# A change to a kernel

A Trainium2 kernel in raw Bass. Each change is traced through the code before it is run; then its result is given, and at the end why.

## The inputs

The reference program's inputs, by name, type and shape:

~~~text
x: float32 [8, 512, 512]
ctx_1024: float32 [8, 512, 512]
g_xattn: float32 [1]
g_ffn: float32 [1]
L0_xattn_Wq: float32 [1024, 512]
L0_xattn_bq: float32 [1024]
L0_xattn_Wk: float32 [1024, 512]
L0_xattn_bk: float32 [1024]
L0_xattn_Wv: float32 [1024, 512]
L0_xattn_bv: float32 [1024]
L0_xattn_Wo: float32 [512, 1024]
L0_ffn_w1: float32 [2048, 512]
L0_ffn_conv_w: float32 [2048, 1, 3]
L0_ffn_conv_b: float32 [2048]
L0_ffn_w2: float32 [512, 2048]
~~~

## The kernel

This version passes the check below. Parts that the changes do not touch are left out, as marked.

~~~python
from contextlib import ExitStack
import concourse.bass as bass
from concourse import mybir
P = 128
ALU = mybir.AluOpType
ACT = mybir.ActivationFunctionType
F32 = mybir.dt.float32
F32R = mybir.dt.float32r
BF16 = mybir.dt.bfloat16
AX_X = mybir.AxisListType.X
NB, S, D = 8, 512, 512
H, DK = 16, 64
HD = H * DK
F = 2048
DC = D // P
TC = S // P
NP = H // 2
FC = F // P
UP_AHEAD = 6
WP = 4
LN_EPS = 1e-5
QUANT_EPS = 1e-5
ROUND = 1.5 * 2.0**23
STAGES = 3
UNITS = 2 * H
TASKS = []
for _p in range(NP):
    TASKS.append((4 * _p, 1, "K", (_p + 1) % NP, (_p + 1) // NP))
    TASKS.append((4 * _p + 2, 1, "Q", (_p + 1) % NP, (_p + 1) // NP))
    TASKS.append((4 * _p + 3, 1, "V", (_p + 2) % NP, (_p + 2) // NP))
TASKS += [(27, 0, "X", 0, 1), (28, 0, "X", 1, 1), (29, 0, "X", 2, 1), (29, 1, "X", 3, 1)]
SPLIT_CTX = {24: (0, 1), 25: (2,), 26: (3,)}
TASKS.sort(key=lambda t: t[:2])
FIRST_TASKS = [t for t in TASKS if t[4] == 1]
NFIRST, NTASKS = len(FIRST_TASKS), len(TASKS)
class Batch:
    def __init__(self, b, first=False, last=False, two_ahead=True):
        self.b, self.first, self.last, self.two_ahead = b, first, last, two_ahead
    def upto(self, per_batch, n):
        return self.b * per_batch + n
def wait(eng, sem, value):
    if isinstance(value, int) and value <= 0:
        return
    eng.wait_ge(sem, value)
def wait_apart(eng, sem, value):
    eng.wait_ge(sem, value)
    eng.nop(nofuse=True)
def over_batches(eng, body):
    body(Batch(0, first=True))
    with eng.Fori(1, NB - 1) as b:
        body(Batch(b))
    body(Batch(NB - 1, last=True))
def attention_pass(nc, x, ctx_t, wq_t, wk_t, wv_t, bq, bk, bv, ident_dram, context_dram):
    with ExitStack() as stack:
        def sb(name, shape, dt):
            return stack.enter_context(nc.sbuf_tensor(name, shape, dt))
        def sem(name):
            return stack.enter_context(nc.semaphore(name))
        scores = stack.enter_context(nc.psum_tensor("scores", [P, 2, 2, S], F32))
        turned = stack.enter_context(nc.psum_tensor("turned", [P, 2, TC, P], F32))
        proj = stack.enter_context(nc.psum_tensor("proj", [P, S], F32))
        out_acc = stack.enter_context(nc.psum_tensor("out_acc", [P, S], F32))
        weights = {}
        for name in ("v", "k", "q"):
            weights[name] = (sb(f"w{name}H", [P, DC, HD], F32R), sb(f"w{name}L", [P, DC, HD], F32R))
        xnH, xnL = sb("xnH", [P, DC, S], F32R), sb("xnL", [P, DC, S], F32R)
        ctH, ctL = sb("ctH", [P, DC, S], F32R), sb("ctL", [P, DC, S], F32R)
        x_sb = sb("x_sb", [P, TC, D], F32)
        ct_raw = sb("ct_raw", [P, 2, S], F32)
        qHL = sb("qHL", [P, 2, 2, S], F32R)
        kHH = sb("kHH", [P, 2, 2, S], F32R)
        kL = sb("kL", [P, 2, S], F32R)
        vHL = sb("vHL", [P, 2, TC, 4, 2, DK], F32R)
        probs = sb("probs", [P, 2, 2, S], F32)
        ptH, ptL = sb("ptH", [P, TC, S], F32R), sb("ptL", [P, TC, S], F32R)
        low_rows = sb("low_rows", [DK, S], F32)
        context = sb("context", [P, 2, S], F32)
        ident = sb("ident_sb", [P, P], F32)
        bq_sb, bk_sb, bq8 = sb("bq_sb", [P, NP], F32), sb("bk_sb", [P, NP], F32), sb("bq8", [P, NP], F32)
        bv_sb = sb("bv_sb", [DK, H], F32)
        stats, mean_var = sb("stats", [P, TC, 6], F32), sb("mean_var", [P, TC, 2], F32)
        var_eps, rstd, minus_half = sb("var_eps", [P, TC], F32), sb("rstd", [P, TC], F32), sb("minus_half", [P, TC], F32)
        neg_max, row_sum, inv_sum = sb("neg_max", [P, 2, 2], F32), sb("row_sum", [P, 2, 2], F32), sb("inv_sum", [P, 2, 2], F32)
        consts_in = sem("consts_in")
        half_set, bias_scaled = sem("half_set"), sem("bias_scaled")
        stage_in = [sem(f"stage_in{i}") for i in range(STAGES)]
        weight_high, weight_low = sem("weight_high"), sem("weight_low")
        x_in = sem("x_in")
        ct_in = [sem("ct_in0"), sem("ct_in1")]
        ct_high, ct_low = sem("ct_high"), sem("ct_low")
        stats_done, var_done, rstd_done, xn_done = sem("stats_done"), sem("var_done"), sem("rstd_done"), sem("xn_done")
        mean_done = sem("mean_done")
        task_done, task_high, task_low = sem("task_done"), sem("task_high"), sem("task_low")
        k_copied = [sem("k_copied0"), sem("k_copied1")]
        scores_done, max_done, exp_done = sem("scores_done"), sem("max_done"), sem("exp_done")
        inv_done, probs_done = sem("inv_done"), sem("probs_done")
        turned_done, pt_high, pt_low = sem("turned_done"), sem("pt_high"), sem("pt_low")
        pv_done, low_rows_done, context_done = sem("pv_done"), sem("low_rows_done"), sem("context_done")
        stored = [sem("stored0"), sem("stored1")]
        def stage(i):
            i %= STAGES
            return (probs[:, i] if i < 2 else context[:]).rearrange("p a s -> p (a s)")
        order = [(w, c) for w in ("v", "k", "q") for c in range(DC)]
        arrived = {"v": DC, "k": 2 * DC, "q": 3 * DC}
        w_dram = {"q": wq_t, "k": wk_t, "v": wv_t}
        w_scale = {"q": float(DK) ** -0.5, "k": 1.0, "v": 1.0}
        def scores_first(u):
            return u % 4 == 2
        def max_first(u):
            return u % 4 == 1
        def task_count(bt, n):
            return bt.upto(NTASKS, NFIRST + n + 1)
        def tasks_of(bt, u, part):
            return [(n, t[2], t[3], t[4]) for n, t in enumerate(TASKS)
                    if t[0] == u and t[1] == part and not (bt.last and t[4])]
        def done_tasks(bt, kind, which):
            for n, t in enumerate(TASKS):
                if t[2:4] == (kind, which):
                    if t[4] == 0:
                        return task_count(bt, n)
                    if bt.first:
                        return FIRST_TASKS.index(t) + 1
                    return bt.upto(NTASKS, NFIRST + n + 1 - NTASKS)
        def pt_tile(pt, u, q):
            t = 2 * (u % 2) + q
            return pt[:, :, t * P:(t + 1) * P]
        def v_part(which, part):
            t = 2 * (which % 2)
            return vHL[:, which // 2 % 2, t:t + 2, :, part, :]
        def free_v(eng, bt, which, ahead):
            if bt is not None:
                wait(eng, pv_done, bt.upto(H, ahead * H + 4 * (which // 2) - 4))
        def free_pair(eng, bt, which, ahead):
            if bt is not None:
                wait(eng, scores_done, bt.upto(UNITS, ahead * UNITS + 4 * (which - 1)))
        block = stack.enter_context(nc.Block())
        @block.sync
        def _(sp):
            sp.dma_start(x_sb[:], x[0].rearrange("(t p) d -> p t d", p=P)).then_inc(x_in, 16)
            sp.dma_start(ident[:], ident_dram).then_inc(consts_in, 16)
            sp.dma_start(bq_sb[:], bq).then_inc(consts_in, 16)
            sp.dma_start(bk_sb[:], bk).then_inc(consts_in, 16)
            sp.dma_start(bv_sb[:], bv).then_inc(consts_in, 16)
            for i, (w, c) in enumerate(order):
                wait(sp, weight_low, i + 1 - STAGES)
                sp.dma_start(stage(i), w_dram[w][c * P:(c + 1) * P, :]).then_inc(stage_in[i % STAGES], 16)
                if i < 2:
                    sp.dma_start(ct_raw[:, i], ctx_t[0, i * P:(i + 1) * P, :]).then_inc(ct_in[i], 16)
            for c in (2, 3):
                wait(sp, ct_low, c - 1)
                sp.dma_start(ct_raw[:, c % 2], ctx_t[0, c * P:(c + 1) * P, :]).then_inc(ct_in[c % 2], 16)
            def copy_k(bt, count, pair, ahead):
                sp.wait_ge(task_high, count)
                a = pair % 2
                sp.dma_start(kHH[64:128, a, 0].bitcast(F32), kHH[0:64, a, 0].bitcast(F32)).then_inc(k_copied[a], 16)
                sp.dma_start(kHH[0:64, a, 1].bitcast(F32), kHH[64:128, a, 1].bitcast(F32)).then_inc(k_copied[a], 16)
            copy_k(None, [t[2] for t in FIRST_TASKS].index("K") + 1, 0, 0)
            def body(bt):
                for u in range(UNITS):
                    if not bt.last:
                        if u == 2:
                            sp.wait_ge(task_done, done_tasks(bt, "X", TC - 1))
                            sp.dma_start(x_sb[:], x[bt.b + 1].rearrange("(t p) d -> p t d", p=P)).then_inc(x_in, 16)
                        if u in (4, 5):
                            sp.wait_ge(ct_low, bt.upto(DC, u - 1))
                            sp.dma_start(ct_raw[:, u % 2], ctx_t[bt.b + 1, (u - 4) * P:(u - 3) * P, :]).then_inc(ct_in[u % 2], 16)
                        if u == 25:
                            for c in (2, 3):
                                sp.wait_ge(ct_low, bt.upto(DC, DC + c - 1))
                                sp.dma_start(ct_raw[:, c % 2], ctx_t[bt.b + 1, c * P:(c + 1) * P, :]).then_inc(ct_in[c % 2], 16)
                    for n, kind, which, ahead in tasks_of(bt, u, 0) + tasks_of(bt, u, 1):
                        if kind == "K":
                            copy_k(bt, task_count(bt, n), which, ahead)
                    if u % 4 == 1 and not (bt.first and u == 1):
                        store(bt, u // 4 - 1)
                if bt.last:
                    store(bt, NP - 1)
            def store(bt, pair):
                sp.wait_ge(context_done, bt.upto(H, 2 * pair + 2))
                row = bt.b * NP + pair
                sp.dma_start(context_dram[row], context[:, pair % 2]).then_inc(stored[pair % 2], 16)
# ... lines 182 to 185 left out
        def _(pool):
            pool.memset(minus_half[:], -0.5).then_inc(half_set, 1)
            pool.wait_ge(half_set, 1)
            def inverse_deviation(n):
                pool.wait_ge(var_done, n + 1)
                pool.tensor_tensor(rstd[:], var_eps[:], minus_half[:], ALU.pow).then_inc(rstd_done, 1)
            def context_low(base, c):
                pool.wait_ge(ct_high, base + c + 1)
                pool.tensor_tensor(ctL[:, c], ct_raw[:, c % 2], ctH[:, c].bitcast(F32), ALU.subtract).then_inc(ct_low, 1)
            def normalise(bt, u):
                for q in range(2):
                    if q == 0:
                        wait_apart(pool, inv_done, bt.upto(UNITS, u + 1))
                    tile = probs[:, u % 2, q]
                    pool.tensor_scalar(tile, tile, inv_sum[:, u % 2, q:q + 1], 1.0, ALU.mult, ALU.mult).then_inc(probs_done, 1)
            inverse_deviation(0)
            for c in range(DC):
                context_low(0, c)
            def body(bt):
                for u in range(UNITS):
                    normalise(bt, u)
                    if not bt.last:
                        if u == 14:
                            inverse_deviation(bt.b + 1)
                        for c in SPLIT_CTX.get(u, ()):
                            context_low(bt.b * DC + DC, c)
            over_batches(pool, body)
        @block.scalar
        def _(act):
            def copy_scaled(out, in_, scale):
                return act.activation(out, in_, ACT.Copy, scale=scale)
            def context_high(base, c, count):
                act.wait_ge(ct_in[c % 2], base * 8 + 16 * (c // 2 + 1))
                if count is not None:
                    act.wait_ge(task_done, count)
                act.copy(ctH[:, c], ct_raw[:, c % 2]).then_inc(ct_high, 1)
            def high_part(bt, count, kind, which, ahead):
                act.wait_ge(task_done, count)
                if kind == "X":
                    dst = xnH[:, :, which * P:(which + 1) * P]
                    act.copy(dst, proj[:].rearrange("p (c q) -> p c q", c=DC)).then_inc(task_high, 1)
                elif kind == "V":
                    free_v(act, bt, which, ahead)
                    act.copy(v_part(which, 0), proj[:].rearrange("p (t h d) -> p t h d", t=2, h=4)).then_inc(task_high, 1)
                else:
                    free_pair(act, bt, which, ahead)
                    dst, bias = (qHL, bq8) if kind == "Q" else (kHH, bk_sb)
                    a = which % 2
                    act.activation(dst[0:64, a, 0], proj[0:64], ACT.Identity, bias=bias[0:64, which:which + 1])
                    act.activation(dst[64:128, a, 1], proj[64:128], ACT.Identity, bias=bias[64:128, which:which + 1]).then_inc(task_high, 1)
            act.wait_ge(consts_in, 64)
            act.mul(bq8[:], bq_sb[:], w_scale["q"]).then_inc(bias_scaled, 1)
            for c in (0, 1):
                context_high(0, c, None)
            for i, (w, c) in enumerate(order):
                act.wait_ge(stage_in[i % STAGES], 16 * (i // STAGES + 1))
                copy_scaled(weights[w][0][:, c], stage(i), w_scale[w]).then_inc(weight_high, 1)
            for c in (2, 3):
                context_high(0, c, None)
            act.wait_ge(bias_scaled, 1)
            for n, t in enumerate(FIRST_TASKS):
                high_part(None, n + 1, t[2], t[3], 0)
            def exponentials(bt, u):
                act.wait_ge(max_done, bt.upto(UNITS, u + 1))
                wait(act, turned_done, bt.upto(2 * UNITS, 2 * u - 2))
                wait(act, inv_done, bt.upto(UNITS, u - 1))
                for q in range(2):
                    act.activation(probs[:, u % 2, q], scores[:, u % 2, q], ACT.Exp, bias=neg_max[:, u % 2, q:q + 1],
                                   accum_out=row_sum[:, u % 2, q:q + 1]).then_inc(exp_done, 1)
            def turned_high(bt, u):
                for q in range(2):
                    act.wait_ge(turned_done, bt.upto(2 * UNITS, 2 * u + q + 1))
                    if u % 2 == 0 and q == 0:
                        wait(act, pv_done, bt.upto(H, u // 2))
                    act.copy(pt_tile(ptH, u, q), turned[:, q]).then_inc(pt_high, 1)
            def upper_rows(bt, h):
                act.wait_ge(pv_done, bt.upto(H, h + 1))
                wait(act, context_done, bt.upto(H, h))
                act.copy(low_rows[:], out_acc[64:128]).then_inc(low_rows_done, 1)
            exponentials(Batch(0), 0)
            def body(bt):
                for u in range(UNITS):
                    if u % 2 == 1 and not (bt.first and u == 1):
                        upper_rows(bt, u // 2 - 1)
                    for n, kind, which, ahead in tasks_of(bt, u, 0):
                        high_part(bt, task_count(bt, n), kind, which, ahead)
                    if not (bt.first and u == 0):
                        turned_high(bt, u - 1)
                    for n, kind, which, ahead in tasks_of(bt, u, 1):
                        high_part(bt, task_count(bt, n), kind, which, ahead)
                    if not (bt.last and u == UNITS - 1):
                        exponentials(bt, u + 1)
                    if u in SPLIT_CTX and not bt.last:
                        last_reader = next(n for n, t in enumerate(TASKS) if t[2:] == ("K", NP - 1, 0))
                        for c in SPLIT_CTX[u]:
                            context_high(bt.b * DC + DC, c, task_count(bt, last_reader))
                if bt.last:
                    turned_high(bt, UNITS - 1)
# ... lines 284 to 286 left out
        def _(dve):
            def layer_norm_stats(n):
                dve.wait_ge(x_in, n * 16 + 16)
                for t in range(TC):
                    ins = dve.bn_stats(stats[:, t], x_sb[:, t])
                ins.then_inc(stats_done, 1)
                wait_apart(dve, stats_done, n + 1)
                for t in range(TC):
                    ins = dve.bn_aggr(mean_var[:, t], stats[:, t])
                ins.then_inc(mean_done, 1)
                dve.wait_ge(mean_done, n + 1)
                dve.tensor_scalar(var_eps[:], mean_var[:, :, 1], LN_EPS, None, ALU.add).then_inc(var_done, 1)
            def layer_norm(n):
                dve.wait_ge(rstd_done, n + 1)
                for t in range(TC):
                    dve.tensor_scalar(x_sb[:, t], x_sb[:, t], mean_var[:, t, 0:1], rstd[:, t:t + 1],
                                      ALU.subtract, ALU.mult).then_inc(xn_done, 1)
            def low_part(bt, count, kind, which, ahead):
                dve.wait_ge(task_high, count)
                if kind == "X":
                    cols = slice(which * P, (which + 1) * P)
                    dve.tensor_tensor(xnL[:, :, cols], proj[:].rearrange("p (c q) -> p c q", c=DC), xnH[:, :, cols].bitcast(F32),
                                      ALU.subtract).then_inc(task_low, 1)
                elif kind == "V":
                    for t in range(2):
                        src = proj[:, t * 4 * DK:(t + 1) * 4 * DK].rearrange("p (h d) -> p h d", h=4)
                        ins = dve.tensor_tensor(v_part(which, 1)[:, t], src, v_part(which, 0)[:, t].bitcast(F32), ALU.subtract)
                    ins.then_inc(task_low, 1)
                else:
                    a, p = which % 2, slice(which, which + 1)
                    lo, hi = slice(0, 64), slice(64, 128)
                    src, bias = (qHL, bq8) if kind == "Q" else (kHH, bk_sb)
                    dst = (qHL[hi, a, 0], qHL[lo, a, 1]) if kind == "Q" else (kL[lo, a], kL[hi, a])
                    for head, rows in ((0, lo), (1, hi)):
                        ins = dve.scalar_tensor_tensor(dst[head], proj[rows], bias[rows, p], src[rows, a, head].bitcast(F32),
                                                       ALU.add, ALU.subtract)
                    ins.then_inc(task_low, 1)
            layer_norm_stats(0)
            for i, (w, c) in enumerate(order):
                dve.wait_ge(weight_high, i + 1)
                dve.scalar_tensor_tensor(weights[w][1][:, c], stage(i), w_scale[w],
                                         weights[w][0][:, c].bitcast(F32), ALU.mult, ALU.subtract).then_inc(weight_low, 1)
                if i == 0:
                    layer_norm(0)
            for n, t in enumerate(FIRST_TASKS):
                low_part(None, n + 1, t[2], t[3], 0)
            def row_max(bt, u):
                dve.wait_ge(scores_done, bt.upto(UNITS, u + 1))
                wait(dve, exp_done, bt.upto(2 * UNITS, 2 * u - 2))
                dve.tensor_reduce(neg_max[:, u % 2], scores[:, u % 2], AX_X, ALU.max, negate=True).then_inc(max_done, 1)
            def inverse_sum(bt, u):
                dve.wait_ge(exp_done, bt.upto(2 * UNITS, 2 * u + 2))
                wait(dve, probs_done, bt.upto(2 * UNITS, 2 * u - 2))
                dve.reciprocal(inv_sum[:, u % 2], row_sum[:, u % 2]).then_inc(inv_done, 1)
            def turned_low(bt, u):
                for q in range(2):
                    dve.wait_ge(pt_high, bt.upto(2 * UNITS, 2 * u + q + 1))
                    dve.tensor_tensor(pt_tile(ptL, u, q), turned[:, q], pt_tile(ptH, u, q).bitcast(F32), ALU.subtract).then_inc(pt_low, 1)
            def add_context(bt, h):
                dve.wait_ge(low_rows_done, bt.upto(H, h + 1))
                if h % 2 == 0:
                    wait(dve, stored[h // 2 % 2], bt.upto(16 * NP // 2, 16 * (h // 4)))
                rows = slice(64 * (h % 2), 64 * (h % 2) + 64)
                dve.scalar_tensor_tensor(context[rows, h // 2 % 2], out_acc[0:64], bv_sb[:, h % H:h % H + 1], low_rows[:],
                                         ALU.add, ALU.add).then_inc(context_done, 1)
            row_max(Batch(0), 0)
            def body(bt):
                for u in range(UNITS):
                    inverse_sum(bt, u)
                    for n, kind, which, ahead in tasks_of(bt, u, 0):
                        low_part(bt, task_count(bt, n), kind, which, ahead)
                    if max_first(u):
                        row_max(bt, u + 1)
                    if not (bt.first and u == 0):
                        turned_low(bt, u - 1)
                    if not max_first(u) and not (bt.last and u == UNITS - 1):
                        row_max(bt, u + 1)
                    for n, kind, which, ahead in tasks_of(bt, u, 1):
                        low_part(bt, task_count(bt, n), kind, which, ahead)
                    if u % 2 == 1 and not (bt.first and u == 1):
                        add_context(bt, u // 2 - 1)
                    if not bt.last and u == 10:
                        layer_norm_stats(bt.b + 1)
                    if not bt.last and u == 16:
                        layer_norm(bt.b + 1)
                if bt.last:
                    turned_low(bt, UNITS - 1)
                    add_context(bt, H - 1)
            over_batches(dve, body)
        @block.tensor
        def _(pe):
            def terms(high_low_a, high_low_b):
                (aH, aL), (bH, bL) = high_low_a, high_low_b
                return (aH, bH), (aL, bH), (aH, bL)
            def project(bt, count, kind, which, ahead, half=None):
                if half != 1:
                    wait(pe, task_high, count - 1)
                    wait(pe, task_low, count - 1)
                if kind == "X":
                    pe.wait_ge(xn_done, which + 1 if bt is None else bt.upto(TC, TC + which + 1))
                    for c in range(DC):
                        mm = pe.transpose(proj[:, c * P:(c + 1) * P], x_sb[:, which, c * P:(c + 1) * P], ident[:])
                elif kind == "V":
                    if ahead or bt is None:
                        pe.wait_ge(ct_low, DC if bt is None else bt.upto(DC, 2 * DC))
                    v = which // 2
                    for i in range(2):
                        t = 2 * (which % 2) + i
                        out = proj[:, i * 4 * DK:(i + 1) * 4 * DK]
                        n = 0
                        for c in range(DC):
                            for a, b in terms((ctH, ctL), weights["v"]):
                                mm = pe.matmul(out, a[:, c, t * P:(t + 1) * P], b[:, c, v * 4 * DK:(v + 1) * 4 * DK],
                                               start=(n == 0), stop=(n == 3 * DC - 1))
                                n += 1
                else:
                    chunks = range(DC) if half is None else range(half * DC // 2, (half + 1) * DC // 2)
                    n = 3 * chunks[0]
                    for c in chunks:
                        for a, b in terms(weights[kind.lower()], (xnH, xnL) if kind == "Q" else (ctH, ctL)):
                            mm = pe.matmul(proj[:], a[:, c, which * P:(which + 1) * P], b[:, c], start=(n == 0), stop=(n == 3 * DC - 1))
                            n += 1
                if half != 0:
                    mm.then_inc(task_done, 1)
            pe.wait_ge(consts_in, 64)
            for n, t in enumerate(FIRST_TASKS):
                if t[2] in "VKQ":
                    pe.wait_ge(weight_low, arrived[t[2].lower()])
                project(None, n + 1, t[2], t[3], 0)
            def score(bt, u):
                h = u // 2
                head, a = h % 2, h // 2 % 2
                wait(pe, exp_done, bt.upto(2 * UNITS, 2 * u - 2))
                if u % 4 == 0:
                    pe.wait_ge(task_low, task_upto(bt, "Q", h // 2))
                    pe.wait_ge(k_copied[a], bt.upto(32 * NP // 2, 32 * (h // 4 + 1)))
                rows = slice(64 * head, 64 * head + 64)
                for q in range(2):
                    cols = slice((2 * (u % 2) + q) * P, (2 * (u % 2) + q + 1) * P)
                    out = scores[:, u % 2, q]
                    pe.matmul(out, qHL[:, a, head, cols], kHH[:, a, head], start=True, stop=False)
                    mm = pe.matmul(out, qHL[rows, a, head, cols], kL[rows, a], start=False, stop=True)
                mm.then_inc(scores_done, 1)
            def task_upto(bt, kind, which):
                n = next(n for n, t in enumerate(TASKS) if t[2:4] == (kind, which % NP))
                return task_count(bt, n) if which == NP else done_tasks(bt, kind, which)
            def turn(bt, u):
                for q in range(2):
                    pe.wait_ge(probs_done, bt.upto(2 * UNITS, 2 * u + q + 1))
                    wait(pe, pt_high, bt.upto(2 * UNITS, 2 * u + q - 1))
                    wait(pe, pt_low, bt.upto(2 * UNITS, 2 * u + q - 1))
                    for c in range(TC):
                        mm = pe.transpose(turned[:, q, c], probs[:, u % 2, q, c * P:(c + 1) * P], ident[:])
                    mm.then_inc(turned_done, 1)
            def weigh(bt, h):
                pe.wait_ge(pt_high, bt.upto(2 * UNITS, 4 * h + 4))
                pe.wait_ge(pt_low, bt.upto(2 * UNITS, 4 * h + 4))
                if h % 4 == 0:
                    pe.wait_ge(task_low, done_tasks(bt, "V", 2 * (h // 4) + 1))
                wait(pe, context_done, bt.upto(H, h))
                for c in range(TC):
                    v = vHL[:, h // 4 % 2, c, h % 4].rearrange("p a d -> p (a d)")
                    pe.matmul(out_acc[:], v, ptH[:, c], start=(c == 0), stop=False)
                    mm = pe.matmul(out_acc[:], v, ptL[:, c], start=False, stop=(c == TC - 1))
                mm.then_inc(pv_done, 1)
            score(Batch(0, first=True), 0)
            def body(bt):
                for u in range(UNITS):
                    if u % 2 == 1 and not (bt.first and u == 1):
                        weigh(bt, u // 2 - 1)
                    if scores_first(u):
                        score(bt, u + 1)
                        for n, kind, which, ahead in tasks_of(bt, u, 1):
                            project(bt, task_count(bt, n), kind, which, ahead, 0)
                    if not (bt.first and u == 0):
                        turn(bt, u - 1)
                    for n, kind, which, ahead in tasks_of(bt, u, 0):
                        project(bt, task_count(bt, n), kind, which, ahead)
                    if not scores_first(u) and not (bt.last and u == UNITS - 1):
                        score(bt, u + 1)
                    for n, kind, which, ahead in tasks_of(bt, u, 1):
# ... lines 468 to 472 left out
def mlp_pass(nc, x, context_dram, wo_t, w1_t, w2_t, conv_w, conv_b, g_xattn, g_ffn, ident_dram, ident16_dram, out):
    with ExitStack() as stack:
        def sb(name, shape, dt):
            return stack.enter_context(nc.sbuf_tensor(name, shape, dt))
        def sem(name):
            return stack.enter_context(nc.semaphore(name))
        down_acc = stack.enter_context(nc.psum_tensor("down_acc", [P, TC, D], F32))
        wo_acc = stack.enter_context(nc.psum_tensor("wo_acc", [P, D], F32))
        up_acc = stack.enter_context(nc.psum_tensor("up_acc", [P, 2, S], F32))
        misc = stack.enter_context(nc.psum_tensor("misc", [P, S], F32))
# ... lines 483 to 497 left out
        ident, ident16, ones = sb("ident_m", [P, P], F32), sb("ident16_m", [P, P], BF16), sb("ones", [P, P], F32)
# ... lines 499 to 525 left out
        WO_AFTER = {UP_AHEAD + t + 1: t for t in range(1, TC)}
        ADD_AFTER = {UP_AHEAD + 1 + t: t for t in range(TC)}
        QUANTISE_AFTER = {UP_AHEAD + 2 + t: t for t in range(TC)}
        TURN_AFTER = {UP_AHEAD + 3 + t: t for t in range(TC)}
        SPLIT_AFTER = {11: (0, 1), 12: (2, 3), 13: (4, 5)}
        SPLIT_LAST = (6, 7)
        OUT_AT = FC - TC
# ... lines 533 to 535 left out
        def over_batches2(eng, body):
            body(Batch(0, first=True), 0)
            with eng.Fori(0, (NB - 4) // 2) as two:
                body(Batch(two * 2 + 1), 1)
                body(Batch(two * 2 + 2), 0)
            body(Batch(NB - 3), 1)
            body(Batch(NB - 2, two_ahead=False), 0)
            body(Batch(NB - 1, last=True, two_ahead=False), 1)
        @block.sync
        def _(sp):
            def load_context(n, c):
                wait(sp, c_low, n * NP + c - 1)
                sp.dma_start(c_raw[:, c % 2], context_dram[n * NP + c]).then_inc(c_in[c % 2], 16)
            def load_x(n, par, t):
                rows = x[n].rearrange("(t p) d -> t p d", p=P)
                sp.dma_start(x1[:, par, t], rows[t]).then_inc(x_in[t], 16)
            w1_stage = stage.rearrange("p (c f) -> p c f", c=DC)
            w2_stage = stage.rearrange("p (c d) -> p c d", c=FC)
            sp.dma_start(gates[:, 0:1], g_xattn).then_inc(consts_in, 16)
            sp.dma_start(gates[:, 1:2], g_ffn).then_inc(consts_in, 16)
            for c in range(WP):
                sp.dma_start(w1_stage[:, c], w1_t[c * P:(c + 1) * P, :]).then_inc(w_in[c], 16)
            sp.dma_start(ident[:], ident_dram).then_inc(consts_in, 16)
            sp.dma_start(ident16[:], ident16_dram).then_inc(consts_in, 16)
            sp.dma_start(taps[:], conv_w).then_inc(consts_in, 16)
# ... lines 561 to 576 left out
            def body(bt, par):
                if bt.two_ahead:
                    for c in range(NP):
                        load_context(bt.b + 2, c)
                for t in range(TC):
                    sp.wait_ge(out_done, bt.upto(TC, t + 1))
                    rows = out[bt.b].rearrange("(t p) d -> t p d", p=P)
                    sp.dma_start(rows[t], act_out[:, OUT_AT + t]).then_inc(stored[t], 16)
                    if bt.two_ahead:
                        load_x(bt.b + 2, par, t)
# ... lines 587 to 595 left out
            def context_low(n, c):
                pool.wait_ge(c_high, n * NP + c + 1)
                pool.tensor_tensor(cL[:, c], c_raw[:, c % 2], cH[:, c].bitcast(F32), ALU.subtract).then_inc(c_low, 1)
            def inverse_deviation(n, t):
                pool.wait_ge(var_done, n * TC + t + 1)
                pool.tensor_tensor(rstd[:, t:t + 1], var_eps[:, t:t + 1], minus_half[:, t:t + 1], ALU.pow).then_inc(rstd_done, 1)
# ... lines 602 to 607 left out
            def add_left_tap(n, f):
                pool.wait_ge(products_done, n * FC + f + 1)
                pool.tensor_tensor(conv[:, f % 2], conv[:, f % 2], left_tap[:, f % 2], ALU.add).then_inc(left_added, 1)
# ... lines 611 to 633 left out
        def _(act):
            def magnitudes(i, c, junk):
                act.wait_ge(w_in[c], 16 * (i + 1))
                piece = slice(c * D * F // P // WP, (c + 1) * D * F // P // WP)
                junk = junk[:].rearrange("p c s -> p (c s)")
                act.activation(junk[:, piece], stage[:, piece], ACT.Abs, accum_out=abs_sum[:, i, c:c + 1]).then_inc(w_summed, 1)
# ... lines 640 to 643 left out
            act.wait_ge(wo_in, 16)
            act.copy(woH[:], wo_stage).then_inc(wo_high, 1)
            def context_high(n, c, count):
                act.wait_ge(c_in[c % 2], 64 * n + 16 * (c // 2 + 1))
                wait(act, wo_done, count)
                act.copy(cH[:, c], c_raw[:, c % 2]).then_inc(c_high, 1)
            def copy_xqT(n, par, t):
                act.wait_ge(xqT_turned, n * TC + t + 1)
                cols = misc[:].bitcast(BF16)[:, 0:D].rearrange("p (c q) -> p c q", c=DC)
                act.copy(xqT[:, par, :, t * P:(t + 1) * P], cols).then_inc(xqT_done, 1)
            def copy_up_scale(n):
                act.wait_ge(up_spread, n + 1)
                wait(act, hidden_done, n * FC)
                act.copy(up_scale[:], misc[:]).then_inc(up_scale_done, 1)
            for c in range(NP):
                context_high(0, c, 0)
# ... lines 660 to 667 left out
            def tap_products(n, f):
                act.wait_ge(hidden_done, n * FC + f + 1)
                act.activation(left_tap[:, f % 2], hidden[:, f % 2, 0:S], ACT.Copy, scale=taps[:, f, 0:1])
                wait(act, act_done, n * FC + f - 1)
                act.activation(conv[:, f % 2], hidden[:, f % 2, 1:S + 1], ACT.Identity, bias=conv_bias[:, f:f + 1],
                               scale=taps[:, f, 1:2]).then_inc(products_done, 1)
            def silu(n, f, first=False):
                act.wait_ge(conv_done, n * FC + f + 1)
                if first:
                    if f == 0:
                        act.wait_ge(w_free, 2)
                elif f < UP_AHEAD:
                    act.wait_ge(act_q_done, n * FC - FC + f + 1)
                elif f == UP_AHEAD:
                    act.wait_ge(act_q_done, n * FC)
                if f >= OUT_AT:
                    wait(act, stored[f - OUT_AT], n * 16)
                act.activation(act_out[:, f], conv[:, f % 2], ACT.Silu).then_inc(act_done, 1)
# ... lines 686 to 689 left out
            def body(bt, par):
# ... lines 691 to 711 left out
                wait(act, scaled_odd, bt.upto(FC // 2, 0))
                act.copy(down_quant[:], misc[:]).then_inc(down_quant_done, 1)
                if not bt.last:
                    for f in range(2, UP_AHEAD):
# ... lines 716 to 719 left out
        def _(dve):
            class Chain:
                def __init__(self, before):
                    self.before, self.n = before, 0
                def then(self, ins, apart=False):
                    self.n += 1
                    ins.then_inc(dve_step, 1)
                    (wait_apart if apart else wait)(dve, dve_step, self.before + self.n)
            def add_attention(chain, n, par, t):
                dve.wait_ge(wo_done, n * TC + t + 1)
                dve.wait_ge(x_in[t], (n + 1) * 16)
                dve.scalar_tensor_tensor(x1[:, par, t], wo_acc[:] if t == 0 else down_acc[:, t], tanh_gates[:, 0:1], x1[:, par, t], ALU.mult, ALU.add).then_inc(x1_done, 1)
                dve.wait_ge(x1_done, n * TC + t + 1)
                chain.then(dve.bn_stats(stats[:, t], x1[:, par, t]), apart=True)
                chain.then(dve.bn_aggr(mean_var[:, t], stats[:, t]))
                dve.tensor_scalar(var_eps[:, t:t + 1], mean_var[:, t, 1:2], LN_EPS, None, ALU.add).then_inc(var_done, 1)
            def quantise_tile(chain, n, par, t):
                dve.wait_ge(rstd_done, n * TC + t + 1)
# ... lines 738 to 744 left out
                wait(dve, xqT_turned, n * TC + t + 1 - TC)
                dve.tensor_scalar(xq[:, t], tile, ROUND, None, ALU.subtract).then_inc(xq_done, 1)
                if t == 0:
                    wait(dve, up_scale_done, n)
                ins = dve.tensor_scalar(up_diag_sb[:, t], ident[:], up_gain[:, col], None, ALU.mult)
                if t == TC - 1:
                    ins.then_inc(up_diag, 1)
            head = Chain(0)
            def quantise_weight(i, wq):
                dve.wait_ge(w_total, i + 1)
                head.then(dve.tensor_reduce(abs_total[:, i:i + 1], down_acc[:, 0, i * WP:(i + 1) * WP], AX_X, ALU.add))
                head.then(dve.tensor_scalar(w_mean[:, i:i + 1], abs_total[:, i:i + 1], 1.0 / (D * F), QUANT_EPS, ALU.mult, ALU.max))
                head.then(dve.reciprocal(w_inv[:, i:i + 1], w_mean[:, i:i + 1]))
                head.then(dve.tensor_scalar(stage, stage, w_inv[:, i:i + 1], ROUND, ALU.mult, ALU.add))
                wq = wq[:].rearrange("p c s -> p (c s)")
                dve.tensor_scalar(wq, stage, ROUND, 1.0, ALU.subtract, ALU.min).then_inc(w_free, 1)
                dve.wait_ge(w_free, i + 1)
                dve.tensor_scalar(wq, wq, -1.0, None, ALU.max).then_inc(w_ready, 1)
            quantise_weight(0, w1q)
            dve.wait_ge(consts_in, 96)
# ... lines 765 to 773 left out
            HEAD = head.n
            OWN, AHEAD = 6, 7 * TC
            def scale_hidden(n, f):
                dve.wait_ge(up_done, n * FC + f + 1)
                if f == 0:
                    dve.wait_ge(up_scale_done, n + 1)
                wait(dve, conv_done, n * FC + f - 1)
                dve.tensor_tensor(hidden[:, f % 2, 1:S + 1], up_acc[:, f % 2], up_scale[:], ALU.mult).then_inc(hidden_done, 1)
            def add_right_tap(n, f):
                dve.wait_ge(left_added, n * FC + f + 1)
                dve.scalar_tensor_tensor(conv[:, f % 2], hidden[:, f % 2, 2:S + 2], taps[:, f, 2:3], conv[:, f % 2],
                                         ALU.mult, ALU.add).then_inc(conv_done, 1)
# ... lines 786 to 789 left out
            def largest(slot, begin, end):
                return dve.tensor_reduce(act_max[:, slot], act_out[:, begin:end].rearrange("p f s -> p s f"), AX_X, ALU.max,
                                         apply_absolute_value=True)
            def body(bt, par):
# ... lines 794 to 821 left out
                for t in range(TC):
                    ins = dve.tensor_scalar(down_diag_sb[:, t], ident[:], down_inv[:, t:t + 1], None, ALU.mult)
                ins.then_inc(down_diag, 1)
                dve.tensor_scalar(out_gain[:], down_step[:], down_gain[:], None, ALU.mult)
                if not bt.last:
# ... lines 827 to 846 left out
        def _(pe):
            def wo_tile(n, t):
# ... lines 849 to 855 left out
                for c in range(NP):
                    for a, b in ((cH, woH), (cL, woH), (cH, woL)):
                        mm = pe.matmul(acc, a[:, c, t * P:(t + 1) * P], b[:, c], start=(i == 0), stop=(i == 3 * NP - 1))
                        i += 1
                mm.then_inc(wo_done, 1)
            def turn_xq(n, t):
                pe.wait_ge(xq_done, n * TC + t + 1)
                if t > 0:
                    pe.wait_ge(xqT_done, n * TC + t)
                else:
                    wait(pe, down_quant_done, n - 1)
                out = misc[:].bitcast(BF16)
                for c in range(DC):
                    mm = pe.transpose(out[:, c * P:(c + 1) * P], xq[:, t, c * P:(c + 1) * P], ident16[:])
                mm.then_inc(xqT_turned, 1)
            def spread_up_scale(n):
                pe.wait_ge(up_diag, n + 1)
                pe.wait_ge(xqT_done, n * TC + TC)
                pe.matmul(misc[:], ones[:], up_diag_sb[:].rearrange("p t k -> p (t k)"), start=True, stop=True).then_inc(up_spread, 1)
            def total_magnitude(i):
                pe.wait_ge(w_summed, (i + 1) * WP)
                pe.matmul(down_acc[:, 0, i * WP:(i + 1) * WP], ones[:], abs_sum[:, i], start=True, stop=True).then_inc(w_total, 1)
# ... lines 878 to 888 left out
            def up(n, par, f):
                wait(pe, hidden_done, n * FC + f - 1)
                for c in range(DC):
                    mm = pe.matmul(up_acc[:, f % 2], w1q[:, c, f * P:(f + 1) * P], xqT[:, par, c], start=(c == 0), stop=(c == DC - 1))
                mm.then_inc(up_done, 1)
            pe.wait_ge(w_ready, 1)
            for f in range(UP_AHEAD):
# ... lines 896 to 900 left out
            def down(bt, f):
                pe.wait_ge(act_q_done, bt.upto(FC, f + 1))
                if f == 0:
                    wait(pe, out_done, bt.upto(TC, 0))
                    if not bt.last:
                        pe.wait_ge(x1_done, bt.upto(TC, 2 * TC))
                for t in range(TC):
                    mm = pe.matmul(down_acc[:, t], act_q[:, f, t * P:(t + 1) * P], w2q[:, f], start=(f == 0), stop=(f == FC - 1))
                if f == FC - 1:
                    mm.then_inc(down_done, 1)
            def body(bt, par):
                for f in range(UP_AHEAD, FC):
# ... lines 913 to 924 left out
                for t in range(TC):
                    mm = pe.transpose(misc[:, t * P:(t + 1) * P], act_max[:, 0, t * P:(t + 1) * P], ident[:])
                mm.then_inc(max_turned, 1)
                if not bt.last:
                    up(bt.b + 1, 1 - par, 2)
# ... lines 930 to 940 left out
def gated_cross_attention_block(nc, x, ctx_t, wq_t, wk_t, wv_t, bq, bk, bv, wo_t, w1_t, w2_t, conv_w, conv_b,
                                g_xattn, g_ffn, ident, ident16, out):
    context_dram = nc.dram_tensor("context_dram", [NB * NP, P, S], F32).ap()
    attention_pass(nc, x, ctx_t, wq_t, wk_t, wv_t, bq, bk, bv, ident, context_dram)
    mlp_pass(nc, x, context_dram, wo_t, w1_t, w2_t, conv_w, conv_b, g_xattn, g_ffn, ident, ident16, out)
def kernel(x, ctx_1024, g_xattn, g_ffn, L0_xattn_Wq, L0_xattn_bq, L0_xattn_Wk, L0_xattn_bk, L0_xattn_Wv, L0_xattn_bv,
# ... lines 947 to 951 left out
    def turned(a, *axes):
        return np.ascontiguousarray(np.transpose(np.asarray(a), axes or None))
# ... lines 954 to 968 left out
    args = {name: nc.dram_tensor(f"in_{name}", a.shape, mybir.dt.from_np(a.dtype), kind="ExternalInput").ap()
            for name, a in arrays.items()}
    out = nc.dram_tensor("out_x", (NB, S, D), F32, kind="ExternalOutput").ap()
# ... lines 972 to 975 left out
~~~

## The check

Each version is built for the chip and then run in the instruction-level simulator with its race detector on. The run must end, and the outputs must be finite and agree with the reference within bounds. A version can fail by a data race, a semaphore race, a deadlock, NaN or inf, wrong values, a read of memory that it has not written, or a refusal by the build. The simulator fills memory that was never written with NaN and refuses most reads of bytes that still belong to an earlier tile.

## Change 1, to the kernel above

~~~diff
--- before.py
+++ after.py
@@ -33,6 +33,8 @@
 TASKS.sort(key=lambda t: t[:2])
 FIRST_TASKS = [t for t in TASKS if t[4] == 1]
 NFIRST, NTASKS = len(FIRST_TASKS), len(TASKS)
+assert [t[2:4] for t in FIRST_TASKS] == [("X", 0), ("V", 0), ("X", 1), ("K", 0), ("X", 2), ("X", 3), ("Q", 0), ("V", 1)]
+FIRST_AFTER = {3: (0,), 5: (1,), 7: (2,), 9: (3,), 10: (4,), 11: (5, 6, 7)}
 class Batch:
     def __init__(self, b, first=False, last=False, two_ahead=True):
         self.b, self.first, self.last, self.two_ahead = b, first, last, two_ahead
@@ -108,6 +110,8 @@
             return u % 4 == 2
         def max_first(u):
             return u % 4 == 1
+        def bank(bt, count):
+            return out_acc if bt is None and count % 2 == 0 else proj
         def task_count(bt, n):
             return bt.upto(NTASKS, NFIRST + n + 1)
         def tasks_of(bt, u, part):
@@ -144,11 +148,9 @@
             for i, (w, c) in enumerate(order):
                 wait(sp, weight_low, i + 1 - STAGES)
                 sp.dma_start(stage(i), w_dram[w][c * P:(c + 1) * P, :]).then_inc(stage_in[i % STAGES], 16)
-                if i < 2:
-                    sp.dma_start(ct_raw[:, i], ctx_t[0, i * P:(i + 1) * P, :]).then_inc(ct_in[i], 16)
-            for c in (2, 3):
-                wait(sp, ct_low, c - 1)
-                sp.dma_start(ct_raw[:, c % 2], ctx_t[0, c * P:(c + 1) * P, :]).then_inc(ct_in[c % 2], 16)
+                if i < DC:
+                    wait(sp, ct_low, i - 1)
+                    sp.dma_start(ct_raw[:, i % 2], ctx_t[0, i * P:(i + 1) * P, :]).then_inc(ct_in[i % 2], 16)
             def copy_k(bt, count, pair, ahead):
                 sp.wait_ge(task_high, count)
                 a = pair % 2
@@ -221,18 +223,19 @@
                 act.copy(ctH[:, c], ct_raw[:, c % 2]).then_inc(ct_high, 1)
             def high_part(bt, count, kind, which, ahead):
                 act.wait_ge(task_done, count)
+                acc = bank(bt, count)
                 if kind == "X":
                     dst = xnH[:, :, which * P:(which + 1) * P]
-                    act.copy(dst, proj[:].rearrange("p (c q) -> p c q", c=DC)).then_inc(task_high, 1)
+                    act.copy(dst, acc[:].rearrange("p (c q) -> p c q", c=DC)).then_inc(task_high, 1)
                 elif kind == "V":
                     free_v(act, bt, which, ahead)
-                    act.copy(v_part(which, 0), proj[:].rearrange("p (t h d) -> p t h d", t=2, h=4)).then_inc(task_high, 1)
+                    act.copy(v_part(which, 0), acc[:].rearrange("p (t h d) -> p t h d", t=2, h=4)).then_inc(task_high, 1)
                 else:
                     free_pair(act, bt, which, ahead)
                     dst, bias = (qHL, bq8) if kind == "Q" else (kHH, bk_sb)
                     a = which % 2
-                    act.activation(dst[0:64, a, 0], proj[0:64], ACT.Identity, bias=bias[0:64, which:which + 1])
-                    act.activation(dst[64:128, a, 1], proj[64:128], ACT.Identity, bias=bias[64:128, which:which + 1]).then_inc(task_high, 1)
+                    act.activation(dst[0:64, a, 0], acc[0:64], ACT.Identity, bias=bias[0:64, which:which + 1])
+                    act.activation(dst[64:128, a, 1], acc[64:128], ACT.Identity, bias=bias[64:128, which:which + 1]).then_inc(task_high, 1)
             act.wait_ge(consts_in, 64)
             act.mul(bq8[:], bq_sb[:], w_scale["q"]).then_inc(bias_scaled, 1)
             for c in (0, 1):
@@ -240,11 +243,12 @@
             for i, (w, c) in enumerate(order):
                 act.wait_ge(stage_in[i % STAGES], 16 * (i // STAGES + 1))
                 copy_scaled(weights[w][0][:, c], stage(i), w_scale[w]).then_inc(weight_high, 1)
-            for c in (2, 3):
-                context_high(0, c, None)
-            act.wait_ge(bias_scaled, 1)
-            for n, t in enumerate(FIRST_TASKS):
-                high_part(None, n + 1, t[2], t[3], 0)
+                if i in (1, 2):
+                    context_high(0, i + 1, None)
+                if i == 4:
+                    act.wait_ge(bias_scaled, 1)
+                for n in FIRST_AFTER.get(i, ()):
+                    high_part(None, n + 1, *FIRST_TASKS[n][2:4], 0)
             def exponentials(bt, u):
                 act.wait_ge(max_done, bt.upto(UNITS, u + 1))
                 wait(act, turned_done, bt.upto(2 * UNITS, 2 * u - 2))
@@ -303,13 +307,14 @@
                                       ALU.subtract, ALU.mult).then_inc(xn_done, 1)
             def low_part(bt, count, kind, which, ahead):
                 dve.wait_ge(task_high, count)
+                acc = bank(bt, count)
                 if kind == "X":
                     cols = slice(which * P, (which + 1) * P)
-                    dve.tensor_tensor(xnL[:, :, cols], proj[:].rearrange("p (c q) -> p c q", c=DC), xnH[:, :, cols].bitcast(F32),
+                    dve.tensor_tensor(xnL[:, :, cols], acc[:].rearrange("p (c q) -> p c q", c=DC), xnH[:, :, cols].bitcast(F32),
                                       ALU.subtract).then_inc(task_low, 1)
                 elif kind == "V":
                     for t in range(2):
-                        src = proj[:, t * 4 * DK:(t + 1) * 4 * DK].rearrange("p (h d) -> p h d", h=4)
+                        src = acc[:, t * 4 * DK:(t + 1) * 4 * DK].rearrange("p (h d) -> p h d", h=4)
                         ins = dve.tensor_tensor(v_part(which, 1)[:, t], src, v_part(which, 0)[:, t].bitcast(F32), ALU.subtract)
                     ins.then_inc(task_low, 1)
                 else:
@@ -318,7 +323,7 @@
                     src, bias = (qHL, bq8) if kind == "Q" else (kHH, bk_sb)
                     dst = (qHL[hi, a, 0], qHL[lo, a, 1]) if kind == "Q" else (kL[lo, a], kL[hi, a])
                     for head, rows in ((0, lo), (1, hi)):
-                        ins = dve.scalar_tensor_tensor(dst[head], proj[rows], bias[rows, p], src[rows, a, head].bitcast(F32),
+                        ins = dve.scalar_tensor_tensor(dst[head], acc[rows], bias[rows, p], src[rows, a, head].bitcast(F32),
                                                        ALU.add, ALU.subtract)
                     ins.then_inc(task_low, 1)
             layer_norm_stats(0)
@@ -328,8 +333,8 @@
                                          weights[w][0][:, c].bitcast(F32), ALU.mult, ALU.subtract).then_inc(weight_low, 1)
                 if i == 0:
                     layer_norm(0)
-            for n, t in enumerate(FIRST_TASKS):
-                low_part(None, n + 1, t[2], t[3], 0)
+                for n in FIRST_AFTER.get(i, ()):
+                    low_part(None, n + 1, *FIRST_TASKS[n][2:4], 0)
             def row_max(bt, u):
                 dve.wait_ge(scores_done, bt.upto(UNITS, u + 1))
                 wait(dve, exp_done, bt.upto(2 * UNITS, 2 * u - 2))
@@ -379,20 +384,22 @@
                 (aH, aL), (bH, bL) = high_low_a, high_low_b
                 return (aH, bH), (aL, bH), (aH, bL)
             def project(bt, count, kind, which, ahead, half=None):
+                acc = bank(bt, count)
                 if half != 1:
-                    wait(pe, task_high, count - 1)
-                    wait(pe, task_low, count - 1)
+                    left = count - (2 if bt is None and kind != "Q" else 1)
+                    wait(pe, task_high, left)
+                    wait(pe, task_low, left)
                 if kind == "X":
                     pe.wait_ge(xn_done, which + 1 if bt is None else bt.upto(TC, TC + which + 1))
                     for c in range(DC):
-                        mm = pe.transpose(proj[:, c * P:(c + 1) * P], x_sb[:, which, c * P:(c + 1) * P], ident[:])
+                        mm = pe.transpose(acc[:, c * P:(c + 1) * P], x_sb[:, which, c * P:(c + 1) * P], ident[:])
                 elif kind == "V":
                     if ahead or bt is None:
                         pe.wait_ge(ct_low, DC if bt is None else bt.upto(DC, 2 * DC))
                     v = which // 2
                     for i in range(2):
                         t = 2 * (which % 2) + i
-                        out = proj[:, i * 4 * DK:(i + 1) * 4 * DK]
+                        out = acc[:, i * 4 * DK:(i + 1) * 4 * DK]
                         n = 0
                         for c in range(DC):
                             for a, b in terms((ctH, ctL), weights["v"]):
@@ -404,7 +411,7 @@
                     n = 3 * chunks[0]
                     for c in chunks:
                         for a, b in terms(weights[kind.lower()], (xnH, xnL) if kind == "Q" else (ctH, ctL)):
-                            mm = pe.matmul(proj[:], a[:, c, which * P:(which + 1) * P], b[:, c], start=(n == 0), stop=(n == 3 * DC - 1))
+                            mm = pe.matmul(acc[:], a[:, c, which * P:(which + 1) * P], b[:, c], start=(n == 0), stop=(n == 3 * DC - 1))
                             n += 1
                 if half != 0:
                     mm.then_inc(task_done, 1)
~~~

### Trace

1. The diff, hunk by hunk.
 - Module level: an assert on the order of `FIRST_TASKS`, and `FIRST_AFTER`, which maps weight pieces to start-up tasks.
 - `bank(bt, count)`: picks `out_acc` for even start-up counts, otherwise `proj`.
 - sync: all four `ct_raw` loads move into the weight loop (`ct_low`, `ct_in`).
 - `high_part`: reads `acc`, writes the same SBUF targets.
 - scalar start-up: `context_high` 2 and 3, the `bias_scaled` wait and the start-up tasks move into the weight loop.
 - `low_part`: reads `acc`.
 - vector start-up: tasks move into the weight loop.
 - `project`: writes `acc`, and waits on `count - 2` rather than `count - 1` at start-up, except for Q.

2. The assert. Tasks with ahead 1 are V for `_p` 6 and 7 at (27,1) and (31,1), K for `_p` 7 at (28,1), Q for `_p` 7 at (30,1), and X at (27,0), (28,0), (29,0), (29,1). Sorted by unit and part: X0, V0, X1, K0, X2, X3, Q0, V1. This equals the asserted list. Counts 1 to 8 therefore use proj, out_acc, proj, out_acc, proj, out_acc, proj, out_acc. `FIRST_AFTER` covers indices 0 to 7 once each, in rising order, so `task_high` and `task_low` still rise in task order.

3. Context loads. SP at i=0 and 1 waits on nothing (`i - 1` is at most 0) and loads pieces 0 and 1. At i=2 it loads stage 2, waits `ct_low` 1, and loads piece 2 into slot 0. At i=3 it waits `weight_low` 1, loads stage 0, waits `ct_low` 2, and loads piece 3 into slot 1. Can a load overwrite a slot still being read? `ct_low` c+1 comes from Pool after `pool.wait_ge(ct_high, base + c + 1)`, so both ScalarE's and Pool's reads are behind it. The second increment on each `ct_in` is issued only after the first 16 was consumed, so no two DMAs share a semaphore in flight.

4. Can those loads deadlock? ScalarE performs `context_high` 0 and 1 before the loop. Pool needs `var_done` first, which needs only `x_in`, SP's first DMA. It then gives `ct_low` 1 and 2. ScalarE after i=1 waits `ct_in[0]` 32, which SP reaches through `ct_low` 1. After i=2 it waits `ct_in[1]` 32, which needs `weight_low` 1; VectorE gives that from `weight_high` 1, at i=0. No cycle exists. Later SP waits only on `weight_low` i-2.

5. Start-up tasks, in time order, testing for a cycle among ScalarE, VectorE, PE and SP.
 - X0, after i=3: PE needs `xn_done` 1. VectorE runs `layer_norm(0)` after i=0, so it is available.
 - V0, after i=5: PE needs `weight_low` 4 and `ct_low` 4. VectorE posts 4 at i=3 before its first `low_part`; piece 3 was split after ScalarE's i=2. The stage for i=5 needs `weight_low` 3.
 - X1, after i=7: left is 1; task 1's low part runs at VectorE i=3. The stage for i=7 needs `weight_low` 5, posted at i=4, after `low_part` 0.
 - K0, after i=9: PE needs `weight_low` 8, posted at i=7 before VectorE waits for `task_high` 3. Left is 2, satisfied by V0's low part at i=5. The stage for i=9 needs `weight_low` 7.
 - X2, after i=10: left is 3, from VectorE i=7. The stage for i=10 needs 8.
 - X3, after i=11: left is 4, from K0's low part at i=9. The stage for i=11 needs 9, posted at i=8, which needs only `weight_high` 9.
 - Q0: needs `weight_low` 12, posted at VectorE i=11 before its `low_part` of X3; `weight_high` 12 precedes ScalarE's wait for task 6. Left is 6.
 - V1: left is 6.
 Every wait is met by something earlier, so the loop drains.

6. Bank reuse. Does PE overwrite a bank before its readers finish? Count n and n-2 share a bank, and `left = count - 2` waits both `task_high` and `task_low` for n-2. Q0 at 7 waits 6, covering X2 at 5. V1 at 8 waits 6, covering X3 in `out_acc`. PE writing n while ScalarE and VectorE read n-1 touches a different tensor; both `proj` and `out_acc` are [128, 512] fp32, 2 KiB, one bank each. The Trainium skill's PSUM page says different banks run clean while any two engines in one bank and quadrant collide, so the alternation is what matters.

7. ScalarE against VectorE in one bank: VectorE reads n only after `task_high` n, and ScalarE's next read of that bank is n+2, gated by `task_done` n+2, itself after `task_low` n. V0 writes two halves of `out_acc`, each with its own `start`; the first half's group is complete by then, and the PSUM page says only bits, not data, are cleared. No open group is lost.

8. Data, not only banks, under the looser wait. X tasks read `x_sb` behind `xn_done`. V and K read `ctH`, `ctL` and their weights: V waits `ct_low` 4, and K follows V on PE; `weight_low` thresholds cover both parts, since VectorE waited for `weight_high`. Q alone reads task results, `xnH` and `xnL`, and keeps `count - 1` = 6, covering X3. That exception closes the most likely fault here.

9. Hand-over to steady state. The first loop task has count 9, `bt` is set, so it uses `proj` and waits 8. Who guards `out_acc` when `weigh` first writes it? `wait(pe, context_done, 0)` is vacuous for batch 0, so the question is real. The line `pe.wait_ge(task_low, done_tasks(bt, "V", 2 * (h // 4) + 1))` with h=0 gives V1's index 7, plus 1, so 8: VectorE has finished reading V1 in `out_acc`, and ScalarE before it. `weigh` is the only later PE writer, and ScalarE's `upper_rows` waits `pv_done`.

10. Biases. ScalarE's `bias_scaled` wait now sits at i=4, ahead of K0 at i=9 and Q0 at i=11. VectorE's use of `bq8` and `bk_sb` follows `task_high`, behind ScalarE's `consts_in` wait.

11. Stage aliasing. Stages are `probs` and `context`. The interleaved tasks write only `xnH/xnL`, `vHL`, `kHH`, `kL` and `qHL`. The first exponentials wait `max_done`, posted by VectorE after i=11, so all stage reads are over.

12. `copy_k` waits `task_high` 4 = K0, unchanged, after SP's loop, which was shown to end. `score` 0 waits `task_low` 7 and `k_copied` 32.

13. Operand legality: `acc` has the same shape, dtype and space as `proj`, and partition starts 0 and 64 are unchanged. In loop bodies `bank` returns at `bt is None`, so a symbolic count never meets `%`. Left-out lines 468 to 472 close the PE body and are unchanged.

14. Weighing: no fault was found. The riskiest new access is `weigh`'s first write of `out_acc` after V1, closed by the `task_low` 8 wait in step 9; next is Q0's read of `xnL`, closed by its wait on 6. The forecast is that the version runs to the end with matching outputs.

Verdict before the run: it passes the check (chance of passing: 93 in 100).

### Result

The version passed the check.

## Why change 1 passed

A near version failed with a data race:

~~~text
RaceCondition: Single-core race (core 0)
READ(xnH) without proper synchronization with prior op WRITE(xnH) which is Activation instruction #24, but this READ is only synchronized with Activation instructions through #23.
Prior Instruction I-897 : ACT TensorCopy wait:S[task_done]>=6 out=[dt.float32r@xnH_set+384:[[2048, 128], [512, 4], [1, 128]]] in=[dt.float32@out_acc_set:[[512, 128], [1, 512]]]  update:S[task_high]++1
[cut]
~~~

From that version to this one:

~~~diff
--- before.py
+++ after.py
@@ -387,6 +387,7 @@
                 acc = bank(bt, count)
                 if half != 1:
-                    wait(pe, task_high, count - (2 if bt is None else 1))
-                    wait(pe, task_low, count - (2 if bt is None else 1))
+                    left = count - (2 if bt is None and kind != "Q" else 1)
+                    wait(pe, task_high, left)
+                    wait(pe, task_low, left)
                 if kind == "X":
                     pe.wait_ge(xn_done, which + 1 if bt is None else bt.upto(TC, TC + which + 1))
~~~

The loosened wait in `project` is the riskiest edit. With two banks, a start-up task needs only the task two earlier to have left its bank, so `count - 2` is enough for reusing `proj` and `out_acc`. That wait previously also carried data from task to task.

Among the start-up tasks only Q0, count 7, reads what earlier tasks produce: its matmuls take `(xnH, xnL)` over all columns. X3, count 6, writes the last 128. `left = count - (2 if bt is None and kind != "Q" else 1)` keeps Q0 at 6 for both `task_high` and `task_low`.

The near version used `count - 2` for every start-up task, so Q0 waited for 5. Its message names the `xnH` write as an ACT TensorCopy with `wait:S[task_done]>=6`, reading `out_acc_set` and writing at offset 384, which is 3 × 128. That is `high_part` of X3. The reader, cut from the message, is likely Q0's matmul. `xnL` had the same gap, from the waits; not run to a report.

In the kernel before the change, `count - 1` protected this for every task. The rule comes from the code and the message: a wait on a semaphore that counts tasks, such as `task_high`, covers a read of a task's result only if its value reaches that task's own count.

On a chip. No chip run of this version is shown, and a pass in the simulator leaves that open.

The trace in hindsight. The forecast was right. Step 8 decided it: it separates data from bank reuse and finds Q0 the only start-up reader of task results, held at 6; the near version's message confirms that need. Step 1 is wrong that all four `ct_raw` loads move into the weight loop: pieces 0 and 1 were already in it under `if i < 2`, and only pieces 2 and 3 move. Step 5 has one loose phrase: `weight_low` 9 at i=8 "needs only `weight_high` 9". VectorE first passes i=7, where `low_part` of X1 waits for `task_high` 3. ScalarE gives that after its own i=7 and before `weight_high` 9, so no cycle follows and the conclusion stands. Step 13 says lines 468 to 472 "close the PE body"; that rests on left-out lines, though the diff touches none of them. The pass settles, for the simulator, the deadlock doubt of steps 4 and 5 and the `out_acc` hand-over of step 9, where `task_low` 8 recounts correctly.

To carry over. When a second accumulator bank lets a wait drop from the previous task to the one before it, list which tasks read SBUF results of the immediately preceding task, and check that each still waits for that writer's count.
